# A change to a kernel

A Trainium2 kernel in raw Bass. Each change is traced through the code before it is run; then its result is given, and at the end why.

## The inputs

From the reference program:

~~~python
kernel_name = 'mk_seq_postln_d1_jaxref_r8_5fa99a'
_drawn_inputs = setup_inputs
def setup_inputs(seed: int=0):
    np.random.seed(seed)
    _w = jnp.asarray
    def _L0_attn_setup():
        import jax, jax.numpy as jnp
        import numpy as np
        from jax import lax
        D_MODEL, D_STATE, D_CONV, EXPAND = (128, 16, 4, 2)
        D_INNER = EXPAND * D_MODEL
        B, L = (2, 256)
        key = jax.random.key(seed)
        ks = jax.random.split(key, 8)
        s_in = 1.0 / np.sqrt(D_MODEL)
        s_xp = 1.0 / np.sqrt(D_INNER)
        x = jax.random.normal(ks[0], (B, L, D_MODEL), dtype=jnp.float32)
        W_in = jax.random.uniform(ks[1], (2 * D_INNER, D_MODEL), minval=-s_in, maxval=s_in)
        conv_w = jax.random.uniform(ks[2], (D_INNER, 1, D_CONV), minval=-0.5, maxval=0.5)
        conv_b = jax.random.uniform(ks[3], (D_INNER,), minval=-0.5, maxval=0.5)
        W_xproj = jax.random.uniform(ks[4], (1 + 2 * D_STATE, D_INNER), minval=-s_xp, maxval=s_xp)
        W_dt = jax.random.uniform(ks[5], (D_INNER, 1), minval=-1.0, maxval=1.0)
        b_dt = jax.random.uniform(ks[6], (D_INNER,), minval=-1.0, maxval=1.0)
        A_log = jnp.log(jnp.broadcast_to(jnp.arange(1, D_STATE + 1, dtype=jnp.float32), (D_INNER, D_STATE)))
        D = jnp.ones((D_INNER,), dtype=jnp.float32)
        W_out = jax.random.uniform(ks[7], (D_MODEL, D_INNER), minval=-s_xp, maxval=s_xp)
        return {'x': x, 'W_in': W_in, 'conv_w': conv_w, 'conv_b': conv_b, 'W_xproj': W_xproj, 'W_dt': W_dt, 'b_dt': b_dt, 'A_log': A_log, 'D': D, 'W_out': W_out}
    _L0_attn_in = _L0_attn_setup()
    def _L0_ffn_setup():
        import jax, jax.numpy as jnp
        import numpy as np
        D_MODEL = 128
        HIDDEN = 512
        N_EXPERTS = 8
        TOP_K = 2
        key = jax.random.key(seed)
        k_x, k_r, k_w1, k_w2 = jax.random.split(key, 4)
        x = jax.random.normal(k_x, (2, 128, D_MODEL), dtype=jnp.float32)
        Wr = jax.random.normal(k_r, (D_MODEL, N_EXPERTS), dtype=jnp.float32) * 0.02
        W1 = jax.random.normal(k_w1, (N_EXPERTS, D_MODEL, HIDDEN), dtype=jnp.float32) * 0.02
        W2 = jax.random.normal(k_w2, (N_EXPERTS, HIDDEN, D_MODEL), dtype=jnp.float32) * 0.02
        return {'x': x, 'Wr': Wr, 'W1': W1, 'W2': W2}
    _L0_ffn_in = _L0_ffn_setup()
    _d = {'L0_attn_x': _L0_attn_in['x'], 'L0_attn_W_in': _L0_attn_in['W_in'], 'L0_attn_conv_w': _L0_attn_in['conv_w'], 'L0_attn_conv_b': _L0_attn_in['conv_b'], 'L0_attn_W_xproj': _L0_attn_in['W_xproj'], 'L0_attn_W_dt': _L0_attn_in['W_dt'], 'L0_attn_b_dt': _L0_attn_in['b_dt'], 'L0_attn_A_log': _L0_attn_in['A_log'], 'L0_attn_D': _L0_attn_in['D'], 'L0_attn_W_out': _L0_attn_in['W_out'], 'L0_ffn_Wr': _L0_ffn_in['Wr'], 'L0_ffn_W1': _L0_ffn_in['W1'], 'L0_ffn_W2': _L0_ffn_in['W2']}
    _x0 = _d['L0_attn_x']
    _d['L0_attn_x'] = jax.random.normal(jax.random.fold_in(jax.random.key(seed), 1), (8, 512, 128), dtype=_x0.dtype)
    del _x0
    return _d
def setup_inputs(seed=0):
    import zlib
    import numpy as np
    out = dict(_drawn_inputs(seed))
    spreads = {'L0_attn_D': (1.0, 0.6)}
    factors = {'L0_attn_W_xproj': 8.0, 'L0_attn_W_dt': 8.0, 'L0_attn_b_dt': 8.0, 'L0_attn_A_log': 8.0}
    for name, (base, spread) in spreads.items():
        noise = np.random.default_rng([zlib.crc32(name.encode()), seed]).standard_normal(out[name].shape)
        drawn = base * np.exp(spread * noise) if base else spread * noise
        out[name] = jnp.asarray(drawn.astype(out[name].dtype))
    for name, factor in factors.items():
        out[name] = (out[name] * factor).astype(out[name].dtype)
    return out
~~~

## The kernel

This version passes the check below. Parts that the changes do not touch are left out, as marked.

~~~python
import concourse.bass as bass
from concourse import mybir
from contextlib import ExitStack
F32 = mybir.dt.float32
BF16 = mybir.dt.bfloat16
ALU = mybir.AluOpType
ACT = mybir.ActivationFunctionType
P = 128
B, L, DM = 8, 512, 128
DI, NS, KC = 256, 16, 4
NH = DI // P
TT = L // P
NT = B * TT
EPS = 1e-5
NE, HID = 8, 512
HC = HID // P
RING = 8
NSL = -(-(NT + NE - 1) // RING) * RING
STAGE = 4
XW = DM + 2
NTOK = NT * P
GT = 4
NG = NT // GT
LOG_PQ = [(1.0093576036046876, 1.1060657414085027), (-0.08225355201896584, 3.257478545131043),
          (-1.42473938465796, 2.7021118179052617), (-2.321691391327299, 0.43240818485899907)]
LOG_C = 0.005232626352594947
class Batch:
    def __init__(self, pair, base):
        self.pair, self.base = pair, base
        self.n = 2 * pair + base
        self.turn = pair + base // 2
        self.par = base % 2
        self.first = isinstance(pair, int) and self.n == 0
    def step(self, d):
        return Batch(self.pair, self.base + d)
    def unit(self, s):
        return self.n * NS + s
class Tile:
    def __init__(self, ring, base):
        self.n = RING * ring + base
        self.const = isinstance(self.n, int)
        self.k, self.turn = base % RING, ring + base // RING
        self.s = base % STAGE
        self.sturn = RING // STAGE * ring + base // STAGE
def wait(eng, sem, value):
    if isinstance(value, int) and value <= 0:
        return
    eng.wait_ge(sem, value)
def build(nc, x, xT, winN, winzT, conv_w, conv_b, wxT, w_dt, b_dt, a_log, d_skip, woutT, wr, w1, w2, out):
    ctx = ExitStack()
    with ctx:
        def sb(name, shape, dt=F32):
            return ctx.enter_context(nc.sbuf_tensor(name, shape, dt))
        def pb(name, shape, dt=F32):
            return ctx.enter_context(nc.psum_tensor(name, shape, dt))
        def sem(name):
            return ctx.enter_context(nc.semaphore(name))
# ... lines 58 to 65 left out
        A = sb("A", [P, NH, NS])
# ... lines 67 to 73 left out
        pick = sb("pick", [96, 2 * NS, P], BF16)
# ... lines 75 to 79 left out
        xc = sb("xc", [P, 2, NH, L])
# ... lines 81 to 85 left out
        delta = sb("delta", [P, 2, NH, L])
        u = sb("u", [P, 2, NH, L])
        parts = sb("parts", [96, 2, L], BF16)
# ... lines 89 to 97 left out
        NB4 = 4
        da = sb("da", [P, NB4, NH, L])
        hs = sb("hs", [P, NB4, NH, L])
# ... lines 101 to 115 left out
        XS = TT * XW
# ... lines 117 to 146 left out
        ve2 = sb("ve2", [P, STAGE])
        rs2 = sb("rs2", [P, STAGE])
        num = sb("num", [P, STAGE], mybir.dt.uint32)
        toki = sb("toki", [P, NT], mybir.dt.int32)
        ones_f = sb("ones_f", [P, NE])
        trif = sb("trif", [P, P])
        iot = sb("iot", [P, NT, NE], mybir.dt.int32)
        tnoi = sb("tnoi", [1, NSL, NE], mybir.dt.int32)
        c_d = nc.dram_tensor("C_rows", (2, NS, L), F32, kind="Internal").ap()
        xs_d = nc.dram_tensor("sorted_tokens", (NSL * P, XW), F32, kind="Internal").ap()
        BU = [pb(f"BU{i}", [P, NH, L]) for i in range(2)]
        CB = pb("CB", [P, L])
        Y = pb("Y", [P, NH, L])
        PJ = pb("PJ", [P, L])
        s_w = sem("weights_in")
        s_id = sem("ident_made")
        s_pick = sem("pick_made")
        s_rows = sem("rows_made")
        s_diag = sem("diag_made")
        s_prep = sem("dve_prep")
        s_wcp = sem("wconv_product")
        s_wcc = sem("wconv_copied")
        s_A = sem("A_made")
        s_xT = [sem(f"xT_in{i}") for i in range(2)]
        s_xt = [sem(f"xtok_in{i}") for i in range(2)]
# ... lines 172 to 178 left out
        s_lg = sem("log_steps")
        s_dl = sem("delta_ready")
        s_u = sem("u_ready")
        s_bc = sem("bc_ready")
        s_hi = sem("bc_high")
# ... lines 184 to 188 left out
        s_sz = sem("silu_z_ready")
        s_B = sem("B_spread")
        s_cr = sem("C_rows_ready")
        s_cd = sem("C_rows_in_dram")
        s_C = [sem(f"C_spread{i}") for i in range(NB4)]
        s_a = sem("decay_ready")
        s_ub = sem("ub_ready")
        s_h = sem("h_ready")
        s_hc = sem("hc_ready")
        s_y = sem("y_summed")
# ... lines 199 to 243 left out
        def sequences(eng, body, last):
            body(Batch(0, 0))
            with eng.Fori(0, (B - 2) // 2) as pair:
                body(Batch(pair, 1))
                body(Batch(pair, 2))
            last(Batch(0, B - 1))
        def sorted_tiles(eng, step):
            for i in range(RING):
                step(lambda d, i=i: Tile(0, i + d))
            with eng.Fori(1, NSL // RING - 1) as ring:
                for i in range(RING):
                    step(lambda d, i=i: Tile(ring, i + d))
            for i in range(RING):
                step(lambda d, i=i: Tile(NSL // RING - 1, i + d))
        @block.sync
        def _(sp):
# ... lines 260 to 267 left out
            sp.dma_start(xs_d.rearrange("(j p) c -> p j c", p=P),
                         zero[:, :].unsqueeze(1).to_broadcast([P, NSL, XW])).then_inc(s_zf, 16)
            def load_tokens(b):
                sp.dma_start(xtok[:, b.par, :, :], x[:, bass.ds(b.n * TT, TT), :]).then_inc(s_xt[b.par], 16)
            def c_out(b):
                sp.wait_ge(s_cr, b.n + 1)
                sp.dma_start(c_d[b.par], crow[NS:2 * NS, b.par, :]).then_inc(s_cd, 16)
            def spread_c(b, s):
                if s == 0:
                    sp.wait_ge(s_cd, 16 * (b.n + 1))
                if s % 2 == 1:
                    wait(sp, s_hc, b.unit(s) - NB4 + 2)
                sp.dma_start(csb[:, s % NB4, :],
                             c_d[b.par, s:s + 1, :].to_broadcast([P, L])).then_inc(s_C[s % NB4], 16)
            load_tokens(Batch(0, 0))
            c_out(Batch(0, 0))
            def body(b):
                for s in range(NS):
                    if s == 12 and not b.first:
                        sp.wait_ge(s_oa, b.n)
                    spread_c(b, s)
                    if s == 12:
                        load_tokens(b.step(1))
                    if s == 14:
                        c_out(b.step(1))
            def last_body(b):
                for s in range(NS):
                    spread_c(b, s)
            sequences(sp, body, last_body)
            sp.wait_ge(s_hc, B * NS)
            sp.dma_start(w1_sb.rearrange("p (e h) -> p e h", e=NE), w1).then_inc(s_we, 16)
            sp.wait_ge(s_y, B * NS * NH)
            sp.dma_start(w2_sb.rearrange("p (e k c) -> p e k c", e=NE, k=HC), w2).then_inc(s_we, 16)
            def load_tile(j):
                wait(sp, s_r2, j.n - RING + 1)
                wait(sp, s_num, j.n - RING + 1)
                sp.dma_start(xs_sb[:, j.k, :], xs_d[bass.ds(j.n * P, P), :]).then_inc(s_xs[j.k], 16)
# ... lines 305 to 307 left out
            def step(tile):
                j = tile(RING)
                if not j.const or j.n < NSL:
                    load_tile(j)
            sorted_tiles(sp, step)
        @block.tensor
        def _(pe):
# ... lines 315 to 324 left out
            def conv(b, h, taps=range(KC)):
# ... lines 326 to 334 left out
                for k in taps:
                    last = nc.tensor.matmul(PJ[:, :], wconv[:, h, k, :], xflat[:, bass.ds(b.n * XS + k, L)],
                                            start=(k == 0), stop=(k == KC - 1))
                if KC - 1 in taps:
                    last.then_inc(s_conv, 1)
            def dt(b):
                pe.wait_ge(s_xc, b.n + 1)
                for h in range(NH):
                    last = nc.tensor.matmul(PJ[:, :], wdtb[:, h, :], xc[:, b.par, h, :],
                                            start=(h == 0), stop=(h == NH - 1))
                last.then_inc(s_dt, 1)
            def bc(b):
                pe.wait_ge(s_dtu, 4 * (b.n + 1))
                for h in range(NH):
                    last = nc.tensor.matmul(PJ[0:96, :], wbc[:, h, :, :].rearrange("p a s -> p (a s)"),
                                            xc[:, b.par, h, :], start=(h == 0), stop=(h == NH - 1))
                last.then_inc(s_bc, 1)
            def z(b, h):
                if h == 0:
                    pe.wait_ge(s_rest, b.n + 1)
                    pe.wait_ge(s_cr, b.n + 1)
                    wait(pe, s_oa, b.n - 1)
                else:
                    pe.wait_ge(s_zr, 2 * b.n + 1)
                nc.tensor.matmul(PJ[:, :], winz[:, h * P:(h + 1) * P], xflat[:, bass.ds(b.n * XS + KC - 1, L)],
                                 start=True, stop=True).then_inc(s_z, 1)
            def out_proj(b, after_rest, tiles=range(TT)):
                if 0 in tiles:
                    pe.wait_ge(s_yg, b.n + 1)
                if after_rest:
                    pe.wait_ge(s_rest, b.n + 3)
                    pe.wait_ge(s_cr, b.n + 3)
                for j in tiles:
                    for h in range(NH):
                        last = nc.tensor.matmul(PJ[:, j * P:(j + 1) * P], yg[:, h, j * P:(j + 1) * P],
                                                wout[:, h, :], start=(h == 0), stop=(h == NH - 1))
                if TT - 1 in tiles:
                    last.then_inc(s_o, 1)
            def spread_b(b, s, h):
                m = NH * b.unit(s) + h
                if s == 0 and h == 0:
                    pe.wait_ge(s_lo, b.n + 1)
                wait(pe, s_h, m - 3)
                nc.tensor.matmul(BU[s % 2][:, h, :], pick[:, s, :], parts[:, b.par, :],
                                 start=True, stop=True).then_inc(s_B, 1)
            def y_sum(b, s, h):
                n = b.unit(s)
                if s == 0:
                    wait(pe, s_y2, 0 if b.first else 2 * b.n + h - 1)
                pe.wait_ge(s_hc, n + 1)
                nc.tensor.matmul(Y[:, h, :], ident[:, :], hc[:, s % NB4, h, :],
                                 start=(s == 0), stop=(s == NS - 1)).then_inc(s_y, 1)
            pe.wait_ge(s_pick, 1)
            pe.wait_ge(s_prep, 3)
            first = Batch(0, 0)
            conv(first, 0)
            conv(first, 1)
            dt(first)
            bc(first)
            z(first, 0)
            z(first, 1)
            YLAG = 4
            def half_slot(b, s, h, more):
                spread_b(b, s, h)
                if s >= YLAG:
                    y_sum(b, s - YLAG, h)
                elif not b.first:
                    y_sum(b.step(-1), s - YLAG + NS, h)
            def body(b):
                nb = b.step(1)
                for s in range(NS):
                    for h in range(NH):
                        half_slot(b, s, h, True)
                        if s in (0, 1):
                            conv(nb, 0, [2 * s + h])
                        if s in (3, 4):
                            conv(nb, 1, [2 * (s - 3) + h])
                        if s == 6 and h == 1:
                            dt(nb)
                        if s == 8 and h == 1:
                            bc(nb)
                        if s in (11, 12) and not b.first:
                            out_proj(b.step(-1), s == 11 and h == 0, [2 * (s - 11) + h])
                        if s == 13 and h == 1:
                            z(nb, 0)
                        if s == 15 and h == 1:
                            z(nb, 1)
            def last_body(b):
                for s in range(NS):
                    for h in range(NH):
                        half_slot(b, s, h, False)
                        if s in (6, 7):
                            if s == 6 and h == 0:
                                pe.wait_ge(s_zr, 2 * B)
                            out_proj(b.step(-1), False, [2 * (s - 6) + h])
                for s in range(NS - YLAG, NS):
                    for h in range(NH):
                        y_sum(b, s, h)
                pe.wait_ge(s_h, B * NS * NH)
                pe.wait_ge(s_tri, 6)
                for g in range(NG - 1):
                    turn_tokens(g)
                    if g:
                        logits(g - 1)
                logits(NG - 2)
                pe.wait_ge(s_oa, B - 1)
                out_proj(b, False)
            def turn_tokens(g):
                pe.wait_ge(s_x1, GT * (g + 1))
                wait(pe, s_xTc, g - 1)
                for i in range(GT):
                    last = nc.tensor.transpose(BU[0][:, g % 2, i * P:(i + 1) * P], x1[:, g * GT + i, 0:DM], ident[:, :])
                last.then_inc(s_xTp, 1)
            def logits(g):
                pe.wait_ge(s_xTc, g + 1)
                for i in range(GT):
                    t = g * GT + i
                    last = nc.tensor.matmul(CB[:, t * NE:(t + 1) * NE], x1T[:, g % 2, i * P:(i + 1) * P],
                                            wr_sb[:, :], start=True, stop=True)
                last.then_inc(s_lo8, 1)
# ... lines 455 to 459 left out
            hot_all = hotb[:, :, :].rearrange("p e i -> p (e i)")
            nc.tensor.matmul(Y[:, 0, 0:NE * NT], tri[:, :], hot_all, start=True, stop=True).then_inc(s_rank, 1)
            nc.tensor.matmul(Y[:, 1, 0:NE * NT], ones[:, :], hot_all, start=True, stop=True).then_inc(s_rank, 1)
            def tile_in(j):
                pe.wait_ge(s_xs[j.k], 16 * (j.turn + 1))
                wait(pe, s_txc, j.n)
                nc.tensor.transpose(CB[:, 0:P], xs_sb[:, j.k, 0:DM], ident[:, :]).then_inc(s_tx, 1)
            def expert(j):
                return pe.value_load(exps[0:1, bass.ds(j.n, 1)], min_val=0, max_val=NE - 1)
            def up(j):
                e = expert(j)
                pe.wait_ge(s_txc, j.n + 1)
                wait(pe, s_ge, j.n - 1)
                nc.tensor.matmul(BU[0][:, j.k % 2, :], xsT[:, j.s, :], w1_sb[:, bass.ds(e * HID, HID)],
                                 start=True, stop=True).then_inc(s_m1, 1)
            def turn_hidden(j):
                pe.wait_ge(s_ge, j.n + 1)
                wait(pe, s_thc, j.n - 1)
                for c in range(HC):
                    last = nc.tensor.transpose(BU[1][:, j.k % 2, c * P:(c + 1) * P], hid[:, j.s, c * P:(c + 1) * P],
                                               ident[:, :])
                last.then_inc(s_th, 1)
            def down(j):
                e = expert(j)
                pe.wait_ge(s_thc, j.n + 1)
                wait(pe, s_r2, j.n - 1)
                for c in range(HC):
                    last = nc.tensor.matmul(Y[:, j.k % 2, 0:DM], hidT[:, j.s, c * P:(c + 1) * P],
                                            w2_sb[:, bass.ds(e * (HC * DM) + c * DM, DM)],
                                            start=(c == 0), stop=(c == HC - 1))
                last.then_inc(s_m2, 1)
            def step(tile):
                j = tile(0)
                if not j.const or j.n + 2 < NSL:
                    tile_in(tile(2))
                if not j.const or j.n + 1 < NSL:
                    up(tile(1))
                turn_hidden(j)
                if not j.const or j.n >= 1:
                    down(tile(-1))
# ... lines 500 to 505 left out
            down(Tile(0, NSL - 1))
        @block.scalar
        def _(act):
            act.wait_ge(s_w, 176)
            nc.scalar.activation(A[:, :, :], alog[:, :, :], ACT.Exp).then_inc(s_A, 1)
            act.wait_ge(s_A, 1)
            nc.scalar.mul(A[:, :, :], A[:, :, :], -1.0).then_inc(s_A, 1)
            for h in range(NH):
                act.wait_ge(s_wcp, h + 1)
                nc.scalar.copy(wconv[:, h, :, :].rearrange("p k d -> p (k d)"), PJ[:, :]).then_inc(s_wcc, 1)
            act.wait_ge(s_A, 2)
            act.wait_ge(s_prep, 3)
            def copy_conv(b, h):
                act.wait_ge(s_conv, 2 * b.n + h + 1)
                nc.scalar.activation(cx[:, h, :], PJ[:, :], ACT.Identity, bias=cb[:, h:h + 1]).then_inc(s_cx, 1)
            def silu_x(b):
                act.wait_ge(s_cx, 2 * b.n + 2)
                wait(act, s_y2, 2 * (b.n - 1))
                nc.scalar.activation(xc[:, b.par, :, :], cx[:, :, :], ACT.Silu).then_inc(s_xc, 1)
            def silu_z(b):
                act.wait_ge(s_zr, 2 * b.n + 2)
                wait(act, s_yg, b.n - 1)
                nc.scalar.activation(sz[:, b.par, :, :], zraw[:, :, :], ACT.Silu).then_inc(s_sz, 1)
            def softplus_in(b):
                act.wait_ge(s_dt, b.n + 1)
                wait(act, s_dl, b.n)
                for h in range(NH):
                    nc.scalar.activation(ex[:, h, :], PJ[:, :], ACT.Abs, scale=wdt[:, h:h + 1],
                                         bias=bdt[:, h:h + 1]).then_inc(s_dtu, 1)
                    nc.scalar.activation(relu[:, h, :], PJ[:, :], ACT.Relu, scale=wdt[:, h:h + 1],
                                         bias=bdt[:, h:h + 1]).then_inc(s_dtu, 1)
            def softplus_exp(b):
                act.wait_ge(s_dtu, 4 * (b.n + 1))
                nc.scalar.activation(ex[:, :, :], ex[:, :, :], ACT.Exp, scale=-1.0).then_inc(s_e, 1)
            def square(b, i):
                act.wait_ge(s_e, b.n + 1)
                nc.scalar.activation(sq[:, i, :, :], ex[:, :, :], ACT.Square, bias=logp[:, i:i + 1]).then_inc(s_sq, 1)
            def bc_high(b):
                act.wait_ge(s_bc, b.n + 1)
                wait(act, s_B, (b.n - 1) * NS * NH)
                nc.scalar.copy(parts[:, b.par, :], PJ[0:96, :]).then_inc(s_hi, 1)
            def bc_mid(b):
                act.wait_ge(s_rest, b.n + 1)
                nc.scalar.copy(parts[32:64, b.par, :], rest[32:64, :]).then_inc(s_mid, 1)
                wait(act, s_lo, b.n)
                nc.scalar.copy(mid[64:96, :], rest[64:96, :]).then_inc(s_mid, 1)
            def copy_z(b, h):
                act.wait_ge(s_z, 2 * b.n + h + 1)
                wait(act, s_sz, b.n)
                nc.scalar.copy(zraw[:, h, :], PJ[:, :]).then_inc(s_zr, 1)
            def decay(b, s):
                n = b.unit(s)
                if s == 0:
                    act.wait_ge(s_dl, b.n + 1)
                for h in range(NH):
                    wait(act, s_h, NH * (n - NB4) + h + 1)
                    nc.scalar.activation(da[:, s % NB4, h, :], delta[:, b.par, h, :], ACT.Exp,
                                         scale=A[:, h, s:s + 1]).then_inc(s_a, 1)
            def c_rows(b):
                act.wait_ge(s_bc, b.n + 1)
                for i in range(NB4):
                    wait(act, s_C[i], 16 * (NS // NB4) * (b.n - 1))
                nc.scalar.copy(crow[:, b.par, :], PJ[0:2 * NS, :]).then_inc(s_cr, 1)
            first = Batch(0, 0)
            copy_conv(first, 0)
            copy_conv(first, 1)
            silu_x(first)
            softplus_in(first)
            softplus_exp(first)
# ... lines 575 to 581 left out
            def body(b):
                nb = b.step(1)
                for s in range(NS):
                    decay(b, s)
                    if s == 1 and not b.first:
                        copy_z(b, 1)
                    if s == 4:
                        copy_conv(nb, 0)
                    if s == 7:
                        copy_conv(nb, 1)
                        silu_z(b)
                        silu_x(nb)
                    if s == 9:
                        softplus_in(nb)
                    if s == 10:
                        softplus_exp(nb)
                        square(nb, 0)
                    if s == 11:
                        square(nb, 1)
                        square(nb, 2)
                        bc_high(nb)
                        c_rows(nb)
                    if s == 12:
                        square(nb, 3)
                    if s == 13:
                        bc_mid(nb)
                    if s == 15:
                        copy_z(nb, 0)
            def last_body(b):
                for s in range(NS):
                    decay(b, s)
                    if s == 1:
                        copy_z(b, 1)
                    if s == 4:
                        silu_z(b)
            sequences(act, body, last_body)
            for g in range(NG):
                act.wait_ge(s_xTp, g + 1)
                wait(act, s_lo8, g - 1)
                nc.scalar.copy(x1T[:, g % 2, :], BU[0][:, g % 2, :]).then_inc(s_xTc, 1)
            act.wait_ge(s_dd, 1)
            nc.scalar.activation(wtop[:, :], m2[:, :], ACT.Exp).then_inc(s_ed, 1)
            def copy_tile(j):
                act.wait_ge(s_tx, j.n + 1)
                wait(act, s_m1, j.n - STAGE + 1)
                nc.scalar.copy(xsT[:, j.s, :], CB[:, 0:P]).then_inc(s_txc, 1)
            def gelu(j):
                act.wait_ge(s_m1, j.n + 1)
                wait(act, s_th, j.n - STAGE + 1)
                nc.scalar.activation(hid[:, j.s, :], BU[0][:, j.k % 2, :], ACT.Gelu).then_inc(s_ge, 1)
            def step(tile):
                j = tile(0)
                if not j.const or j.n + 2 < NSL:
                    copy_tile(tile(2))
                if not j.const or j.n + 1 < NSL:
                    gelu(tile(1))
# ... lines 638 to 642 left out
        def _(dve):
            dve.wait_ge(s_w, 176)
            dve.wait_ge(s_id, 2)
            for h in range(NH):
                for k in range(KC):
                    nc.vector.tensor_scalar(diagw[:, h, k, :], ident[:, :], cw[:, h, k:k + 1], None,
                                            ALU.mult).then_inc(s_diag, 1)
            dve.wait_ge(s_iot, 5)
            nc.vector.memset(ones[:, :], 1.0).then_inc(s_tri, 1)
# ... lines 652 to 654 left out
            nc.vector.tensor_copy(tno[:, :, :], tnoi[:, :, :]).then_inc(s_tri, 1)
            nc.vector.memset(ones_f[:, :], 1.0).then_inc(s_tri, 1)
            nc.vector.memset(carry[:, :, :], 1.0).then_inc(s_carry, 1)
            dve.wait_ge(s_carry, 1)
            nc.vector.memset(carry[:, :, 0:1], 0.0).then_inc(s_tri, 1)
            for i, (p, _) in enumerate(LOG_PQ):
                nc.vector.memset(logp[:, i:i + 1], p)
            nc.vector.memset(xTs[:, :, 0:KC - 1], 0.0).then_inc(s_prep, 1)
            for i in range(3):
                last = nc.vector.tensor_copy(wbc[:, :, i, :], wx[:, :, 1:])
            last.then_inc(s_prep, 1)
            nc.vector.tensor_copy(wdtb[:, :, :], wx[:, :, 0:1].to_broadcast([P, NH, P])).then_inc(s_prep, 1)
            dve.wait_ge(s_rows, 5)
            nc.vector.tensor_copy(pick[:, :, :], rows[0:96, :].unsqueeze(2).to_broadcast([96, 2 * NS, P])).then_inc(s_pick, 1)
            def bc_rest(b):
                dve.wait_ge(s_hi, b.n + 1)
                dve.wait_ge(s_cr, b.n + 1)
                wait(dve, s_mid, 2 * b.n)
                nc.vector.tensor_tensor(rest[:, :], PJ[0:96, :], parts[:, b.par, :], ALU.subtract).then_inc(s_rest, 1)
            def bc_low(b):
                dve.wait_ge(s_mid, 2 * b.n + 2)
                nc.vector.tensor_tensor(parts[64:96, b.par, :], rest[64:96, :], mid[64:96, :],
                                        ALU.subtract).then_inc(s_lo, 1)
            def log_step(b, i):
                dve.wait_ge(s_sq, 4 * b.n + i + 1)
                if i:
                    dve.wait_ge(s_lg, 4 * b.n + i)
                before = ex[:, :, :] if i == 0 else sq[:, i - 1, :, :]
                nc.vector.scalar_tensor_tensor(sq[:, i, :, :], sq[:, i, :, :], LOG_PQ[i][1], before,
                                               ALU.add, ALU.mult).then_inc(s_lg, 1)
            def make_delta(b):
                dve.wait_ge(s_lg, 4 * b.n + 4)
                wait(dve, s_a, (b.n - 1) * NS * NH)
                nc.vector.scalar_tensor_tensor(delta[:, b.par, :, :], sq[:, 3, :, :], LOG_C, relu[:, :, :],
                                               ALU.mult, ALU.add).then_inc(s_dl, 1)
            def make_ub(b, s, h):
                if s == 0 and h == 0:
                    dve.wait_ge(s_u, b.n + 1)
                dve.wait_ge(s_B, NH * b.unit(s) + h + 1)
                nc.vector.tensor_tensor(BU[s % 2][:, h, :], BU[s % 2][:, h, :], u[:, b.par, h, :],
                                        ALU.mult).then_inc(s_ub, 1)
            def scan(b, s, h):
                n = b.unit(s)
                dve.wait_ge(s_ub, NH * n + h + 1)
                dve.wait_ge(s_a, NH * n + h + 1)
                if h == 0:
                    wait(dve, s_hc, n - NB4 + 1)
                nc.vector.tensor_tensor_scan(hs[:, s % NB4, h, :], da[:, s % NB4, h, :], BU[s % 2][:, h, :],
                                             0.0, ALU.mult, ALU.add).then_inc(s_h, 1)
            def unit(b, s, more):
                make_ub(b, s, 1)
                scan(b, s, 0)
                if s + 1 < NS:
                    make_ub(b, s + 1, 0)
                elif more:
                    make_ub(b.step(1), 0, 0)
                scan(b, s, 1)
            def add_skip(b):
                wait(dve, s_yg, b.n)
                for h in range(NH):
                    dve.wait_ge(s_y, ((b.n + 1) * NS - 1) * NH + h + 1)
                    nc.vector.scalar_tensor_tensor(y2[:, h, :], xc[:, b.par, h, :], dsk[:, h:h + 1], Y[:, h, :],
                                                   ALU.mult, ALU.add).then_inc(s_y2, 1)
            def add_residual(b):
                dve.wait_ge(s_o, b.n + 1)
                dve.wait_ge(s_xt[b.par], 16 * (b.turn + 1))
                wait(dve, s_x1, TT * b.n)
                nc.vector.tensor_tensor(rs[:, :, :].rearrange("p j c -> p (j c)"), PJ[:, :],
                                        xtok[:, b.par, :, :].rearrange("p j c -> p (j c)"),
                                        ALU.add).then_inc(s_oa, 1)
            def stats(b):
                dve.wait_ge(s_oa, b.n + 1)
                for j in range(TT):
                    nc.vector.bn_stats(st[:, j, :], rs[:, j, :]).then_inc(s_st, 1)
            def mean_var(b):
                wait(dve, s_rstd, b.n)
                dve.wait_ge(s_st, TT * (b.n + 1))
                nc.vector.memset(vare[:, :], EPS).then_inc(s_ve, 1)
                for j in range(TT):
                    nc.vector.bn_aggr(mv[:, j, :], st[:, j, :]).then_inc(s_mv, 1)
                dve.wait_ge(s_mv, TT * (b.n + 1))
                dve.wait_ge(s_ve, 2 * b.n + 1)
                nc.vector.tensor_tensor(vare[:, :], mv[:, :, 1], vare[:, :], ALU.add).then_inc(s_ve, 1)
            def normalize(b):
                dve.wait_ge(s_rstd, b.n + 1)
                for j in range(TT):
                    nc.vector.tensor_scalar(x1[:, bass.ds(b.n * TT + j, 1), 0:DM].rearrange("p a c -> p (a c)"),
                                            rs[:, j, :], mv[:, j, 0:1], rstd[:, j:j + 1],
                                            ALU.subtract, ALU.mult).then_inc(s_x1, 1)
            first = Batch(0, 0)
            for i in range(4):
                log_step(first, i)
            make_delta(first)
            bc_rest(first)
            bc_low(first)
            make_ub(first, 0, 0)
            def body(b):
                nb = b.step(1)
                post = not b.first
                for s in range(NS):
                    unit(b, s, True)
                    if s == 2 and post:
                        add_skip(b.step(-1))
                    if 8 <= s < 12:
                        log_step(nb, s - 8)
                    if s == 9:
                        bc_rest(nb)
                    if s == 11:
                        bc_low(nb)
                    if s == 12:
                        make_delta(nb)
                    if s == 11 and post:
                        add_residual(b.step(-1))
                    if s == 12 and post:
                        stats(b.step(-1))
                    if s == 13 and post:
                        mean_var(b.step(-1))
                    if s == 15 and post:
                        normalize(b.step(-1))
            def last_body(b):
                for s in range(NS):
                    unit(b, s, False)
                    if s == 2:
                        add_skip(b.step(-1))
                    if s == 8:
                        add_residual(b.step(-1))
                    if s == 9:
                        stats(b.step(-1))
                    if s == 10:
                        mean_var(b.step(-1))
                    if s == 12:
                        normalize(b.step(-1))
                add_skip(b)
                add_residual(b)
                stats(b)
                mean_var(b)
                normalize(b)
            sequences(dve, body, last_body)
            steps = [0]
            def link(ins):
                steps[0] += 1
                ins.then_inc(s_rt, 1)
                dve.wait_ge(s_rt, steps[0])
            def per_tile(a):
                return a.unsqueeze(2).to_broadcast([P, NT, NE])
            AX = mybir.AxisListType.X
            nc.vector.tensor_copy(x1[:, :, DM + 1:DM + 2], toki[:, :].unsqueeze(2)).then_inc(s_tok, 1)
            dve.wait_ge(s_lo8, NG)
            dve.wait_ge(s_tri, 6)
# ... lines 804 to 836 left out
            link(nc.vector.tensor_scalar(wtop[:, :], wtop[:, :], 1.0, None, ALU.add))
            nc.vector.reciprocal(x1[:, :, DM:DM + 1], wtop[:, :].unsqueeze(2)).then_inc(s_wt, 1)
            def copy_hidden(j):
                dve.wait_ge(s_th, j.n + 1)
                wait(dve, s_m2, j.n - STAGE + 1)
                nc.vector.tensor_copy(hidT[:, j.s, :], BU[1][:, j.k % 2, :]).then_inc(s_thc, 1)
            def add_expert(j):
                dve.wait_ge(s_m2, j.n + 1)
                wait(dve, s_out[j.s], 16 * j.sturn)
                nc.vector.scalar_tensor_tensor(res[:, j.s, :], Y[:, j.k % 2, 0:DM], xs_sb[:, j.k, DM:DM + 1],
                                               xs_sb[:, j.k, 0:DM], ALU.mult, ALU.add).then_inc(s_r2, 1)
            def stats2(j):
                dve.wait_ge(s_r2, j.n + 1)
                nc.vector.bn_stats(st2[:, j.s, :], res[:, j.s, :]).then_inc(s_st2, 1)
                dve.wait_ge(s_st2, j.n + 1)
                nc.vector.tensor_copy(num[:, j.s:j.s + 1], xs_sb[:, j.k, DM + 1:DM + 2]).then_inc(s_num, 1)
                nc.vector.bn_aggr(mv2[:, j.s, :], st2[:, j.s, :]).then_inc(s_mv2, 1)
            def variance2(j):
                dve.wait_ge(s_mv2, j.n + 1)
                wait(dve, s_pw, j.n - STAGE + 1)
                nc.vector.tensor_scalar(ve2[:, j.s:j.s + 1], mv2[:, j.s, 1:2], EPS, None, ALU.add).then_inc(s_ve2, 1)
            def final_norm(j):
                dve.wait_ge(s_pw, j.n + 1)
                nc.vector.tensor_scalar(res[:, j.s, :], res[:, j.s, :], mv2[:, j.s, 0:1], rs2[:, j.s:j.s + 1],
                                        ALU.subtract, ALU.mult).then_inc(s_fin, 1)
            def step(tile):
                j = tile(0)
                if not j.const or j.n + 1 < NSL:
                    copy_hidden(tile(1))
                add_expert(j)
                if not j.const or j.n >= 2:
                    final_norm(tile(-2))
                stats2(j)
                variance2(j)
# ... lines 871 to 873 left out
            final_norm(Tile(0, NSL - 1))
        @block.gpsimd
        def _(pool):
            nc.gpsimd.memset(ident[:, :], 0.0).then_inc(s_id, 1)
            pool.wait_ge(s_id, 1)
            nc.gpsimd.affine_select(out=ident[:, :], in_=ident[:, :], compare_op=ALU.not_equal, fill=1.0, base=0,
                                    pattern=[[-1, P]], channel_multiplier=1).then_inc(s_id, 1)
            nc.gpsimd.memset(half_neg[:, :], -0.5).then_inc(s_rows, 1)
            nc.gpsimd.memset(rows[:, :], 0.0).then_inc(s_rows, 1)
            for i in range(3):
                pool.wait_ge(s_rows, i + 2)
                nc.gpsimd.affine_select(out=rows[:, :], in_=rows[:, :], compare_op=ALU.not_equal, fill=1.0,
                                        base=-2 * NS * i, pattern=[[-1, 2 * NS]],
                                        channel_multiplier=1).then_inc(s_rows, 1)
            nc.gpsimd.memset(zero[:, :], 0.0).then_inc(s_zc, 1)
            pool.wait_ge(s_zc, 1)
            nc.gpsimd.memset(zero[:, DM + 1:DM + 2], float(NTOK)).then_inc(s_zs, 1)
            nc.gpsimd.iota(iot[:, :, :], pattern=[[0, NT], [-1, NE]], base=NE, channel_multiplier=0).then_inc(s_iot, 1)
            nc.gpsimd.memset(trif[:, :], 1.0).then_inc(s_iot, 1)
            pool.wait_ge(s_iot, 2)
            nc.gpsimd.affine_select(out=trif[:, :], in_=trif[:, :], compare_op=ALU.is_gt, fill=0.0, base=0,
                                    pattern=[[1, P]], channel_multiplier=-1).then_inc(s_iot, 1)
            pool.wait_ge(s_iot, 3)
            nc.gpsimd.iota(tnoi[:, :, :], pattern=[[1, NSL], [0, NE]], base=0, channel_multiplier=0).then_inc(s_iot, 1)
            nc.gpsimd.iota(toki[:, :], pattern=[[P, NT]], base=0, channel_multiplier=1).then_inc(s_iot, 1)
            pool.wait_ge(s_iot, 5)
            def times_c(b, s):
                n = b.unit(s)
                pool.wait_ge(s_h, NH * (n + 1))
                pool.wait_ge(s_C[s % NB4], 16 * (NS // NB4 * b.n + s // NB4 + 1))
                wait(pool, s_y, NH * (n - NB4 + 1))
                nc.gpsimd.tensor_tensor(hc[:, s % NB4, :, :], hs[:, s % NB4, :, :],
                                        csb[:, s % NB4, :].unsqueeze(1).to_broadcast([P, NH, L]),
                                        ALU.mult).then_inc(s_hc, 1)
            def make_u(b):
                pool.wait_ge(s_dl, b.n + 1)
                wait(pool, s_ub, NH * NS * (b.n - 1))
                nc.gpsimd.tensor_tensor(u[:, b.par, :, :], delta[:, b.par, :, :], xc[:, b.par, :, :],
                                        ALU.mult).then_inc(s_u, 1)
            def gate(b):
                pool.wait_ge(s_y2, 2 * (b.n + 1))
                pool.wait_ge(s_sz, b.n + 1)
                wait(pool, s_o, b.n)
                nc.gpsimd.tensor_tensor(yg[:, :, :], y2[:, :, :], sz[:, b.par, :, :], ALU.mult).then_inc(s_yg, 1)
            def norm(b):
                wait(pool, s_x1, TT * b.n)
                pool.wait_ge(s_ve, 2 * b.n + 2)
                nc.gpsimd.tensor_tensor(rstd[:, :], vare[:, :], half_neg[:, :], ALU.pow).then_inc(s_rstd, 1)
            make_u(Batch(0, 0))
            def body(b):
                post = not b.first
                for s in range(NS):
                    times_c(b, s)
                    if s == 3 and post:
                        gate(b.step(-1))
                    if s == 12:
                        make_u(b.step(1))
                    if s == 13 and post:
                        norm(b.step(-1))
            def last_body(b):
                for s in range(NS):
                    times_c(b, s)
                    if s == 3:
                        gate(b.step(-1))
                    if s == 11:
                        norm(b.step(-1))
                gate(b)
                norm(b)
            sequences(pool, body, last_body)
            pool.wait_ge(s_slot, 1)
            pool.wait_ge(s_wt, 1)
            pool.wait_ge(s_tok, 1)
            pool.wait_ge(s_zf, 16)
            pool.wait_ge(s_x1, NT)
            for t in range(NT):
                nc.gpsimd.indirect_dma_start(xs_d, bass.IndirectOffsetOnAxis(ap=slot[:, t:t + 1], axis=0),
                                             x1[:, t, :], None).then_inc(s_sc, 16)
            def scatter(n):
                pool.wait_ge(s_fin, n + 1)
                pool.wait_ge(s_num, n + 1)
                nc.gpsimd.indirect_dma_start(out, bass.IndirectOffsetOnAxis(ap=num[:, n % STAGE:n % STAGE + 1], axis=0),
                                             res[:, n % STAGE, :], None, bounds_check=NTOK - 1,
                                             oob_is_err=False).then_inc(s_out[n % STAGE], 16)
            for n in range(NSL):
                if n >= 2:
                    scatter(n - 2)
                pool.wait_ge(s_ve2, n + 1)
                wait(pool, s_fin, n - STAGE + 1)
                nc.gpsimd.tensor_tensor(rs2[:, n % STAGE:n % STAGE + 1], ve2[:, n % STAGE:n % STAGE + 1],
                                        half_neg[:, 0:1], ALU.pow).then_inc(s_pw, 1)
            scatter(NSL - 2)
            scatter(NSL - 1)
            for k in range(STAGE):
                pool.wait_ge(s_out[k], 16 * NSL // STAGE)
def kernel(**inputs):
    import numpy as np
# ... lines 970 to 992 left out
    args = [nc.dram_tensor(f"in_{k}", v.shape, mybir.dt.from_np(v.dtype), kind="ExternalInput").ap()
            for k, v in arrays.items()]
    out = nc.dram_tensor("out_dram", (NTOK, DM), F32, kind="ExternalOutput").ap()
# ... lines 996 to 999 left out
~~~

## The check

Each version is built for the chip and then run in the instruction-level simulator with its race detector on. The run must end, and the outputs must be finite and agree with the reference within bounds. A version can fail by a data race, a semaphore race, a deadlock, NaN or inf, wrong values, a read of memory that it has not written, or a refusal by the build. The simulator fills memory that was never written with NaN and refuses most reads of bytes that still belong to an earlier tile.

## Change 1, to the kernel above

~~~diff
--- before.py
+++ after.py
@@ -16,6 +16,8 @@
 HC = HID // P
 RING = 8
 NSL = -(-(NT + NE - 1) // RING) * RING
+YLAG = 4
+BLEAD = 0
 STAGE = 4
 XW = DM + 2
 NTOK = NT * P
@@ -156,6 +158,7 @@
         xs_d = nc.dram_tensor("sorted_tokens", (NSL * P, XW), F32, kind="Internal").ap()
         BU = [pb(f"BU{i}", [P, NH, L]) for i in range(2)]
         CB = pb("CB", [P, L])
+        b_bank = lambda s: BU[s % NB4 // 2][:, s % 2, :]
         Y = pb("Y", [P, NH, L])
         PJ = pb("PJ", [P, L])
         s_w = sem("weights_in")
@@ -370,12 +373,11 @@
                                                 wout[:, h, :], start=(h == 0), stop=(h == NH - 1))
                 if TT - 1 in tiles:
                     last.then_inc(s_o, 1)
-            def spread_b(b, s, h):
-                m = NH * b.unit(s) + h
-                if s == 0 and h == 0:
+            def spread_b(b, s):
+                if s == 0:
                     pe.wait_ge(s_lo, b.n + 1)
-                wait(pe, s_h, m - 3)
-                nc.tensor.matmul(BU[s % 2][:, h, :], pick[:, s, :], parts[:, b.par, :],
+                wait(pe, s_ub, b.unit(s) - NB4 + 1)
+                nc.tensor.matmul(b_bank(s), pick[:, s, :], parts[:, b.par, :],
                                  start=True, stop=True).then_inc(s_B, 1)
             def y_sum(b, s, h):
                 n = b.unit(s)
@@ -393,9 +395,13 @@
             bc(first)
             z(first, 0)
             z(first, 1)
-            YLAG = 4
+            for s in range(BLEAD):
+                spread_b(first, s)
             def half_slot(b, s, h, more):
-                spread_b(b, s, h)
+                if h == 0 and s + BLEAD < NS:
+                    spread_b(b, s + BLEAD)
+                elif h == 0 and more:
+                    spread_b(b.step(1), s + BLEAD - NS)
                 if s >= YLAG:
                     y_sum(b, s - YLAG, h)
                 elif not b.first:
@@ -430,7 +436,7 @@
                 for s in range(NS - YLAG, NS):
                     for h in range(NH):
                         y_sum(b, s, h)
-                pe.wait_ge(s_h, B * NS * NH)
+                pe.wait_ge(s_ub, B * NS)
                 pe.wait_ge(s_tri, 6)
                 for g in range(NG - 1):
                     turn_tokens(g)
@@ -515,6 +521,7 @@
                 nc.scalar.copy(wconv[:, h, :, :].rearrange("p k d -> p (k d)"), PJ[:, :]).then_inc(s_wcc, 1)
             act.wait_ge(s_A, 2)
             act.wait_ge(s_prep, 3)
+            act.wait_ge(s_prep, 4)
             def copy_conv(b, h):
                 act.wait_ge(s_conv, 2 * b.n + h + 1)
                 nc.scalar.activation(cx[:, h, :], PJ[:, :], ACT.Identity, bias=cb[:, h:h + 1]).then_inc(s_cx, 1)
@@ -542,7 +549,7 @@
                 nc.scalar.activation(sq[:, i, :, :], ex[:, :, :], ACT.Square, bias=logp[:, i:i + 1]).then_inc(s_sq, 1)
             def bc_high(b):
                 act.wait_ge(s_bc, b.n + 1)
-                wait(act, s_B, (b.n - 1) * NS * NH)
+                wait(act, s_B, (b.n - 1) * NS)
                 nc.scalar.copy(parts[:, b.par, :], PJ[0:96, :]).then_inc(s_hi, 1)
             def bc_mid(b):
                 act.wait_ge(s_rest, b.n + 1)
@@ -557,9 +564,9 @@
                 n = b.unit(s)
                 if s == 0:
                     act.wait_ge(s_dl, b.n + 1)
+                wait(act, s_h, n - NB4 + 1)
                 for h in range(NH):
-                    wait(act, s_h, NH * (n - NB4) + h + 1)
-                    nc.scalar.activation(da[:, s % NB4, h, :], delta[:, b.par, h, :], ACT.Exp,
+                    nc.scalar.activation(da[:, s % NB4, h, 1:], delta[:, b.par, h, 1:], ACT.Exp,
                                          scale=A[:, h, s:s + 1]).then_inc(s_a, 1)
             def c_rows(b):
                 act.wait_ge(s_bc, b.n + 1)
@@ -664,6 +671,7 @@
                 last = nc.vector.tensor_copy(wbc[:, :, i, :], wx[:, :, 1:])
             last.then_inc(s_prep, 1)
             nc.vector.tensor_copy(wdtb[:, :, :], wx[:, :, 0:1].to_broadcast([P, NH, P])).then_inc(s_prep, 1)
+            nc.vector.memset(da[:, :, :, 0:1], 0.0).then_inc(s_prep, 1)
             dve.wait_ge(s_rows, 5)
             nc.vector.tensor_copy(pick[:, :, :], rows[0:96, :].unsqueeze(2).to_broadcast([96, 2 * NS, P])).then_inc(s_pick, 1)
             def bc_rest(b):
@@ -687,28 +695,27 @@
                 wait(dve, s_a, (b.n - 1) * NS * NH)
                 nc.vector.scalar_tensor_tensor(delta[:, b.par, :, :], sq[:, 3, :, :], LOG_C, relu[:, :, :],
                                                ALU.mult, ALU.add).then_inc(s_dl, 1)
-            def make_ub(b, s, h):
-                if s == 0 and h == 0:
+            def make_ub(b, s):
+                n = b.unit(s)
+                if s == 0:
                     dve.wait_ge(s_u, b.n + 1)
-                dve.wait_ge(s_B, NH * b.unit(s) + h + 1)
-                nc.vector.tensor_tensor(BU[s % 2][:, h, :], BU[s % 2][:, h, :], u[:, b.par, h, :],
-                                        ALU.mult).then_inc(s_ub, 1)
-            def scan(b, s, h):
+                dve.wait_ge(s_B, n + 1)
+                wait(dve, s_hc, n - NB4 + 1)
+                nc.vector.tensor_tensor(hs[:, s % NB4, :, :], b_bank(s).unsqueeze(1).to_broadcast([P, NH, L]),
+                                        u[:, b.par, :, :], ALU.mult).then_inc(s_ub, 1)
+            def scan(b, s):
                 n = b.unit(s)
-                dve.wait_ge(s_ub, NH * n + h + 1)
-                dve.wait_ge(s_a, NH * n + h + 1)
-                if h == 0:
-                    wait(dve, s_hc, n - NB4 + 1)
-                nc.vector.tensor_tensor_scan(hs[:, s % NB4, h, :], da[:, s % NB4, h, :], BU[s % 2][:, h, :],
+                dve.wait_ge(s_ub, n + 1)
+                dve.wait_ge(s_a, NH * (n + 1))
+                flat = hs[:, s % NB4, :, :].rearrange("p h t -> p (h t)")
+                nc.vector.tensor_tensor_scan(flat, da[:, s % NB4, :, :].rearrange("p h t -> p (h t)"), flat,
                                              0.0, ALU.mult, ALU.add).then_inc(s_h, 1)
             def unit(b, s, more):
-                make_ub(b, s, 1)
-                scan(b, s, 0)
                 if s + 1 < NS:
-                    make_ub(b, s + 1, 0)
+                    make_ub(b, s + 1)
                 elif more:
-                    make_ub(b.step(1), 0, 0)
-                scan(b, s, 1)
+                    make_ub(b.step(1), 0)
+                scan(b, s)
             def add_skip(b):
                 wait(dve, s_yg, b.n)
                 for h in range(NH):
@@ -747,7 +754,7 @@
             make_delta(first)
             bc_rest(first)
             bc_low(first)
-            make_ub(first, 0, 0)
+            make_ub(first, 0)
             def body(b):
                 nb = b.step(1)
                 post = not b.first
@@ -899,7 +906,7 @@
             pool.wait_ge(s_iot, 5)
             def times_c(b, s):
                 n = b.unit(s)
-                pool.wait_ge(s_h, NH * (n + 1))
+                pool.wait_ge(s_h, n + 1)
                 pool.wait_ge(s_C[s % NB4], 16 * (NS // NB4 * b.n + s // NB4 + 1))
                 wait(pool, s_y, NH * (n - NB4 + 1))
                 nc.gpsimd.tensor_tensor(hc[:, s % NB4, :, :], hs[:, s % NB4, :, :],
~~~

### Trace

1. The diff, hunk by hunk.
 - Constants: `YLAG = 4` moves to module level and `BLEAD = 0` is new.
 - `b_bank(s)` names one bank of `BU`: `BU[s % NB4 // 2][:, s % 2, :]`.
 - `spread_b(b, s)`: one matmul per unit instead of two; it now waits on `s_ub`, and `s_B` rises by 1 per unit.
 - `half_slot`: the spread is issued only at `h == 0`; a `BLEAD` prologue is added.
 - Tail of PE: `s_ub >= B * NS` replaces `s_h >= B * NS * NH`.
 - ACT: a wait `s_prep >= 4`; `bc_high` waits `s_B >= (b.n - 1) * NS`; `decay` waits `s_h >= n - NB4 + 1` and writes only columns `1:` of `da`.
 - DVE: a memset of `da[..., 0:1]` with a fourth `s_prep` increment; `make_ub` writes both halves into `hs` with one `s_ub` increment; `scan` runs in place over 1024 flat elements with one `s_h` increment; `unit` and the first call follow.
 - Pool: `times_c` waits `s_h >= n + 1`.

2. Banks. `BU[i]` is [P, 2, 512] fp32, 4 KiB, so two 2 KiB banks. `b_bank` gives s=0: BU[0] half 0; s=1: BU[0] half 1; s=2: BU[1] half 0; s=3: BU[1] half 1; s=4: BU[0] half 0 again. One matmul of 512 fp32 columns fills one bank. With NS=16 a multiple of 4, the bank is n % 4 across batches too. `spread_b` for unit n waits `s_ub >= n - 3`, so the reads of units 0 to n-4 have ended; n=4 waits for 1, n=127 for 124. Does PE ever write a bank that DVE still reads? The wait `b.unit(s) - NB4 + 1` excludes it.

3. `BLEAD = 0`. The prologue loop has no trips. In `half_slot`, `s + 0 < NS` always holds, so the `elif` is dead. Every unit is spread once, at h=0, and `s_B` equals n+1 after unit n. `make_ub` waits exactly that.

4. `bc_high(nb)` overwrites `parts[:, nb.par]`, last read by batch nb.n-2. Spreads through that batch number (nb.n - 1) * 16, which is the new wait value. This was rescaled correctly.

5. Column zero of `da`. Who writes it before the first scan? The DVE memset does, as `s_prep` number 4 after the memset of `xTs`, `wbc` and `wdtb`. ACT waits for 4 before `decay`, and `scan` waits `s_a`, which ACT raises after that wait, so memset precedes scan by a semaphore chain. Other readers wait `s_prep >= 3`, and all four increments come from DVE in order. `decay` writes `1:` only, so zero remains. At flat position 512 the state is multiplied by 0 and restarts with the second half's first value, so the joined scan matches two scans from 0.0.

6. `hs` reuse. `make_ub` for unit n waits `s_hc >= n - 3`, so `times_c` of unit n-4 has read the slot. `scan` waits `s_ub >= n + 1` for its own in-place input, and `times_c` waits `s_h >= n + 1`. `decay` for unit n waits `s_h >= n - 3`, which frees its `da` slot; `scan` waits `s_a >= 2(n+1)`, and `s_a` is still two per unit.

7. Operand rules. `make_ub` has one PSUM tensor input, broadcast with a zero step, and one SBUF input; the Trainium skill's PSUM page allows at most one PSUM tensor input on VectorE. `scan` has both inputs in SBUF at partition 0, the same quadrant, and writes SBUF fp32. Nothing objectionable here.

8. The units of `s_ub` and `s_h` changed, so every printed wait on them needs a look.
 - `s_h`: `decay`, `times_c` changed; the PE tail moved off it.
 - `s_ub`: `spread_b`, `scan`, PE tail changed. One more remains, in `make_u`, untouched by the diff: `wait(pool, s_ub, NH * NS * (b.n - 1))`, that is 32 * (b.n - 1).
 
 Increments are now 16 per batch, so the total is 128 over eight batches. The old count was 32 per batch. Can the stale value still be met?

9. First trips. `make_u(Batch(0, 0))` gives -32 and is skipped. In batch 0 at s=12, `make_u` of batch 1 gives 0, skipped.
 In batch 1 (pair 0, `Batch(pair, 1)`), `make_u` of batch 2 waits `s_ub >= 32`. Pool has finished `times_c` at s=12, unit 28, so `s_hc` is 29. DVE can go on: `make_ub` of unit 31, issued in `unit(14)`, needs `s_hc >= 28` and `s_B >= 32`; PE's spread of unit 31 needs `s_ub >= 28` and, before it, `y_sum` of unit 26 needs `s_hc >= 27`. So unit 31 is made and `s_ub` reaches 32. Then `make_u` runs, `s_u` becomes 3 and `make_ub` of unit 32 proceeds. This trip is merely later than needed.

10. Next trip, batch 2 (pair 0, `Batch(pair, 2)`). At s=12 Pool calls `make_u(b.step(1))`, batch 3, and waits `s_ub >= 32 * 2 = 64`. Which increments can arrive? DVE makes units up to 47, the last of batch 2, giving `s_ub = 48`. The next call is `make_ub(b.step(1), 0)` in `unit(15)`, with `dve.wait_ge(s_u, b.n + 1)` where b.n is 3, so it needs `s_u >= 4`. The fourth `s_u` increment is the very `make_u(3)` that Pool is holding. Pool waits for 64 from DVE, and DVE stops at 48 waiting for Pool.

11. Could anything else raise `s_ub` or `s_u`? In the printed code `s_ub` is raised only by `make_ub`, and `s_u` only by `make_u`. Both queues issue in program order, so neither can pass its wait. Pool's later `times_c` and `norm` sit behind the stuck wait. Register values do not change the sum: b.n is 2*pair+2+1 = 3 at pair 0. The cycle is independent of timing.

12. Does anything fail before batch 2? `u` reuse is over-guarded by the same stale wait. `make_delta` waits `s_a` at 32 per batch, still right. `y_sum` waits on `s_hc` and raises `s_y`, both unchanged. The order `make_ub(n+1)` before `scan(n)` asks only for `s_hc >= n - 2`, which rests on scans through n-3 already issued. Lines left out around the ACT prologue and tails are not guessed at.

13. Weighing. The slot, bank and in-place accesses hold. The certain fault is the unscaled `NH * NS * (b.n - 1)` in `make_u`, which demands 64 when at most 48 can come, in batch 2. The forecast is a deadlock between Pool and DVE, with PE, ACT and SP stalling behind them.

Verdict before the run: it deadlocks (chance of passing: 2 in 100).

### Result

The version deadlocked.

~~~text
DeadlockException: Deadlock detected!
simulate(): machine quiescent with 12 timeline(s) still parked — deadlock:
  Core 0: DVE waits for PL, PL waits for DVE.
  The program has branches, so an instruction said to be still to come may never run.
  Core 0: DVE is stuck at I-6073 (FusedRegOps, just before kernel.py:704): u_ready (Sem122) is 3 and must be >= 4. PL I-5121 (TensorTensor, kernel.py:918) adds 1 on each pass of its loop, and PL is stuck in that loop at I-5299; 1 more instruction would add to it.
  Core 0: PL is stuck at I-5299 (TensorTensor, kernel.py:918): ub_ready (Sem139) is 48 and must be >= 64. DVE I-3696 (TensorTensor, kernel.py:704) adds 1 on each pass of its loop, and DVE is stuck in that loop at I-6073; 46 more instructions would add to it.
  Core 0: ACT is stuck at I-3007 (Activation, kernel.py:569): h_ready (Sem140) is 47 and must be >= 48. DVE I-3703 (TensorScalarPtr, kernel.py:711) adds 1 on each pass of its loop, and DVE is stuck in that loop at I-6073; 47 more instructions would add to it.
  Core 0: PE is stuck at I-581 (Matmult, kernel.py:387): hc_ready (Sem141) is 45 and must be >= 46. PL I-49
~~~

## Trying a fix

Steps 8 and 10 found it: Pool at I-5299 holds `ub_ready` 48 against 64, DVE at I-6073 holds `u_ready` 3 against 4. `make_u` must count 16 `s_ub` increments per batch, so only its `NH` factor goes; no other stale printed wait remains.

~~~diff
--- before.py
+++ after.py
@@ -915,5 +915,5 @@
             def make_u(b):
                 pool.wait_ge(s_dl, b.n + 1)
-                wait(pool, s_ub, NH * NS * (b.n - 1))
+                wait(pool, s_ub, NS * (b.n - 1))
                 nc.gpsimd.tensor_tensor(u[:, b.par, :, :], delta[:, b.par, :, :], xc[:, b.par, :, :],
                                         ALU.mult).then_inc(s_u, 1)
~~~

For batch 3 the wait becomes 32, already reached when Pool arrives, and it counts exactly the `make_ub` reads of batches 0 and 1, so `u[:, 1]` is free. At batch 7 it asks for 96 of 128. The guard is now exact rather than excessive. The remaining risk is what the deadlock hid: later batches, the PE tail and left-out lines. The printed counts agree there, so a pass is likely. Chance of passing: 92 in 100.

The patched version passed the check.

The run confirms that the patched version ends with accepted values and no race, past batch 2 and through the PE tail; it was not run on a chip. The patch cures the fault and gives up no overlap or part of the change. Deleting the wait is another possible mend, untested: Pool's `times_c` at s = 12 has already waited for a scan of the batch after the last readers of that half of `u`.

## Why change 1 failed

The rule, from the code, is that a wait must count what its producer posts: when one instruction that posts once replaces two that each posted once, every threshold on its semaphore is rescaled with it, in functions the diff does not touch as well. In the earlier passing kernel `make_ub` posted once for each half, so `NH * NS` per batch was the right count. A chip would hang too, since neither increment can arrive.

The trace in hindsight. The forecast was right, and by the real cause. Step 8 decided it by listing every printed wait on `s_ub` and `s_h`, whose unit had changed, and finding the one in `make_u`; step 10 gave the numbers. Recounted, steps 9 and 11 hold as well.

On step 12's question whether something fails before batch 2, the result shows that nothing stopped the run there; it reports no comparison of values. The failing version did not reach the PE wait `s_ub >= B * NS` or the last batch. The patched version ran both and passed, which bears out the slot, bank and in-place accesses of steps 2, 5 and 6 in the simulator. Step 12 left the unprinted lines alone, and the verdict did not rest on them. No second fault showed.

To carry over. When a change alters how many times a semaphore rises per unit, list every wait on that semaphore on every engine, including functions the diff does not touch, and compare each value with the new count on every trip from the first where it exceeds zero to the last: here the first such trip, 32 in batch 1, could still be met, and the next could not.
